# A change to a kernel

A Trainium2 kernel in Tile. Each change is traced through the code before it is run; then its result is given, and at the end why.

## The inputs

From the reference program:

~~~python
kernel_name = 'mk_adaln_d1_jaxref_r4_9b2dc8'
~~~

The reference program's inputs, by name, type and shape:

~~~text
L0_attn_x: float32 [4, 512, 512]
L0_attn_ln1_g: float32 [512]
L0_attn_ln1_b: float32 [512]
L0_attn_ln2_g: float32 [512]
L0_attn_ln2_b: float32 [512]
L0_attn_tm_decay: float32 [512]
L0_attn_tm_first: float32 [512]
L0_attn_tm_mk: float32 [1, 1, 512]
L0_attn_tm_mv: float32 [1, 1, 512]
L0_attn_tm_mr: float32 [1, 1, 512]
L0_attn_Wk: float32 [512, 512]
L0_attn_Wv: float32 [512, 512]
L0_attn_Wr: float32 [512, 512]
L0_attn_Wo: float32 [512, 512]
L0_attn_cm_mk: float32 [1, 1, 512]
L0_attn_cm_mr: float32 [1, 1, 512]
L0_attn_Wkey: float32 [2048, 512]
L0_attn_Wval: float32 [512, 2048]
L0_attn_Wcr: float32 [512, 512]
L0_ffn_Wsh_up: float32 [2, 512, 256]
L0_ffn_Wsh_down: float32 [2, 256, 512]
L0_ffn_Wrt_up: float32 [16, 512, 256]
L0_ffn_Wrt_down: float32 [16, 256, 512]
L0_ffn_W_router: float32 [512, 16]
L0_c: float32 [4, 512]
L0_wmod: float32 [512, 3072]
~~~

## The kernel

This version passes the check below. Parts that the changes do not touch are left out, as marked.

~~~python
from contextlib import ExitStack
import concourse.bass as bass
import concourse.tile as tile
from concourse import mybir
from concourse.masks import make_identity
from concourse._compat import with_exitstack
F32 = mybir.dt.float32
I32 = mybir.dt.int32
AF = mybir.ActivationFunctionType
ALU = mybir.AluOpType
AX = mybir.AxisListType
P = 128
B, T, H = 4, 512, 512
NT = T // P
NK = H // P
FF = 4 * H
NF = FF // P
NG = FF // H
D = 256
ND = D // P
E_SH, E_RT = 2, 16
TOP = 2
N = B * T
NTT = B * NT
N_SLOT = (TOP * N - E_RT) // P + E_RT
ROWS = N_SLOT * P
N_FIRST = 41
N_SURE = TOP * (B - 1) * T // P
EPS = 1e-5
N_ROW_TILES = 64
N_WARM = 6
AHEAD = 3
NEG = -1e38
(LN1_G, LN1_B, LN2_G, LN2_B, FIRST, MK, MV, MR, CK, CR) = range(10)
(SA, CA, GA, SB, CB, GB) = range(6)
@with_exitstack
def adaln_block(
    ctx: ExitStack,
    tc: tile.TileContext,
    x: bass.AP,
    c_t: bass.AP,
    w_mod: bass.AP,
    vecs: bass.AP,
    wk_t: bass.AP,
    wv_t: bass.AP,
    wr_t: bass.AP,
    wo_t: bass.AP,
    wkey_t: bass.AP,
    wval_t: bass.AP,
    wcr_t: bass.AP,
    sh_up: bass.AP,
    sh_down: bass.AP,
    rt_up: bass.AP,
    rt_down: bass.AP,
    w_router: bass.AP,
    out: bass.AP,
):
    tc_guard = tc.manual_schedule(engines={getattr(mybir.EngineType, e) for e in ("PE", "DVE", "Activation", "Pool", "SP")})
    ctx.enter_context(tc_guard)
    nc = tc.nc
    SMALL = dict(allow_small_or_imprecise_dtypes=True)
    const = ctx.enter_context(tc.tile_pool(name="const", bufs=1))
    wpool = ctx.enter_context(tc.tile_pool(name="w", bufs=8))
    tpool = ctx.enter_context(tc.tile_pool(name="t", bufs=N_ROW_TILES))
    stat = ctx.enter_context(tc.tile_pool(name="stat", bufs=8))
    dram = ctx.enter_context(tc.tile_pool(name="dram", bufs=1, space=bass.MemoryType.DRAM))
    psum = ctx.enter_context(tc.tile_pool(name="psum", bufs=4, space=bass.MemoryType.PSUM))
    def bank(name, tag="ps"):
        return psum.tile([P, 512], F32, tag=tag, name=name)
    def row_tile(name, shape=(P, H)):
        return tpool.tile(list(shape), F32, tag="t", name=name)
    def w_tile(name):
        return wpool.tile([P, NK, H], F32, tag="w", name=name)
    def load_w(src, name, parts=1):
        w = w_tile(name)
        n = NK // parts
        rows = src.rearrange("(k p) o -> p k o", p=P)
        for i in range(parts):
            nc.sync.dma_start(w[:, i * n : (i + 1) * n, :], rows[:, i * n : (i + 1) * n, :])
        return w
    def load_mod(i, parts=1):
        return load_w(w_mod[:, i * H : (i + 1) * H], f"wmod_{i}", parts)
    def load_x(b, t, name):
        xt = row_tile(name)
        nc.sync.dma_start(xt, x[b, t * P : (t + 1) * P, :])
        return xt
    cs = const.tile([P, NK, B], F32, tag="cs", name="cs")
    nc.sync.dma_start(cs, c_t)
    vec = const.tile([P, 10, NK], F32, tag="vec", name="vec")
    nc.sync.dma_start(vec, vecs)
    x1s = [None] * B
    x1s[0] = [load_x(0, t, f"x_0_{t}") for t in range(NT)]
    wm = {CA: load_mod(CA, parts=4), SA: load_mod(SA, parts=4)}
    wk, wv = load_w(wk_t, "wk"), load_w(wv_t, "wv")
    x1s[1] = [load_x(1, t, f"x_1_{t}") for t in range(NT)]
    wr, wo = load_w(wr_t, "wr"), load_w(wo_t, "wo")
    ident = const.tile([P, P], F32, tag="ident", name="ident")
    make_identity(nc, ident)
    minus_half = const.tile([P, 1], F32, tag="mhalf", name="minus_half")
    nc.gpsimd.memset(minus_half, -0.5)
    ones = const.tile([P, H], F32, tag="ones", name="ones")
    nc.gpsimd.memset(ones, 1.0)
    cs_wide = const.tile([P, NK, 32], F32, tag="cs_wide", name="cs_wide")
    nc.gpsimd.memset(cs_wide, 0.0)
    csig = const.tile([P, NK, B], F32, tag="csig", name="csig")
    nc.scalar.activation(csig, cs, AF.Sigmoid)
    nc.vector.tensor_mul(cs, cs, csig)
    nc.vector.tensor_copy(cs_wide[:, :, :B], cs)
    warm = bank("ps_warm", "acc")
    for i in range(N_WARM):
        nc.tensor.matmul(warm, ident, ones, start=(i == 0), stop=(i == N_WARM - 1))
    mod_d = dram.tile([6, B, H], F32, tag="mod", name="mod_d")
    def mod_products(rows):
        ps = bank(f"ps_mod_{rows[0]}", "acc")
        for k in range(NK):
            for j, i in enumerate(rows):
                nc.tensor.matmul(
                    ps[32 * j : 32 * (j + 1), :],
                    cs_wide[:, k, :],
                    wm[i][:, k, :],
                    start=(k == 0),
                    stop=(k == NK - 1),
                    tile_position=(0, 32 * j),
                )
        return ps
    def mod_rows(rows, ps):
        row = row_tile(f"row_{rows[0]}")
        n_gates = sum(i in (GA, GB) for i in rows)
        if n_gates:
            at = slice(0, 32 * n_gates)
            mag = row_tile(f"mag_{rows[0]}")
            nc.scalar.activation(mag[at, :], ps[at, :], AF.Abs, scale=2.0)
            nc.vector.tensor_scalar(row[at, :], ps[at, :], 0.0, 0.5, ALU.is_ge, ALU.subtract)
            nc.vector.scalar_tensor_tensor(row[at, :], mag[at, :], 0.5, row[at, :], ALU.max, ALU.mult)
        for j, i in enumerate(rows):
            at = slice(32 * j, 32 * j + B)
            if i in (CA, CB):
                nc.scalar.activation(row[at, :], ps[at, :], AF.Identity, bias=ones[at, 0:1])
            elif i in (SA, SB):
                nc.scalar.activation(row[at, :], ps[at, :], AF.Copy)
            nc.sync.dma_start(mod_d[i], row[at, :])
    def spread(i, b):
        t = row_tile(f"mod_{i}_{b}")
        nc.sync.dma_start(t, mod_d[i, b : b + 1, :].broadcast_to([P, H]))
        return t
    def spread_first(i):
        ps = bank(f"ps_first_{i}", "ps")
        if i == CA:
            nc.tensor.matmul(ps, ones[0:1, :P], ones[0:1, :], start=True, stop=False)
        for k in range(NK):
            nc.tensor.matmul(
                ps, cs[:, k, 0:1].broadcast_to([P, P]), wm[i][:, k, :], start=(k == 0 and i != CA), stop=(k == NK - 1)
            )
        return ps
    def statistics(src, name):
        st = stat.tile([P, 6], F32, tag="st", name=f"st_{name}")
        nc.vector.bn_stats(st, src)
        mv = stat.tile([P, 2], F32, tag="mv", name=f"mv_{name}")
        nc.vector.bn_aggr(mv, st)
        rstd = stat.tile([P, 1], F32, tag="rstd", name=f"rstd_{name}")
        nc.vector.tensor_scalar(rstd, mv[:, 1:2], EPS, None, ALU.add)
        nc.gpsimd.tensor_tensor(rstd, rstd, minus_half, ALU.pow)
        return mv, rstd
    def modulated(dst, src, s, gain, bias):
        mv, rstd = s
        nc.vector.scalar_tensor_tensor(dst, src, mv[:, 0:1], gain, ALU.subtract, ALU.mult)
        nc.vector.scalar_tensor_tensor(dst, dst, rstd, bias, ALU.mult, ALU.add)
    def shift_of(s, name):
        mv, rstd = s
        nm = stat.tile([P, 1], F32, tag="nm", name=f"nm_{name}")
        nc.vector.scalar_tensor_tensor(nm, mv[:, 0:1], -1.0, rstd, ALU.mult, ALU.mult)
        return nm
    def normed(src, s, name):
        mv, rstd = s
        nm = shift_of(s, name)
        n = row_tile(f"xn_{name}")
        nc.scalar.activation(n, src, AF.Identity, scale=rstd, bias=nm)
        return n
    def turned(xn, k, name, tag):
        ps = bank(f"ps_t_{name}_{k}", tag)
        for t in range(NT):
            nc.tensor.transpose(ps[:, t * P : (t + 1) * P], xn[t][:, k * P : (k + 1) * P], ident)
        return ps
    def affine(ps, k, gain, bias, name):
        hT = row_tile(f"hT_{name}_{k}", (P, T))
        nc.scalar.activation(hT, ps, AF.Identity, scale=vec[:, gain, k : k + 1], bias=vec[:, bias, k : k + 1])
        return hT
    def mixed(hT, k, m, name, late=None):
        t = row_tile(f"mix_{name}_{m}_{k}", (P, T))
        nc.scalar.activation(t, hT, AF.Copy, scale=vec[:, m, k : k + 1])
        if m == MR:
            u = row_tile(f"shift_{name}_{m}_{k}", (P, T))
            nc.scalar.activation(u, hT, AF.Copy, scale=inv[:, m - MK, k : k + 1])
            nc.gpsimd.tensor_add(t[:, 1:], t[:, 1:], u[:, : T - 1])
        else:
            def shifted():
                nc.vector.scalar_tensor_tensor(
                    t[:, 1:], hT[:, : T - 1], inv[:, m - MK, k : k + 1], t[:, 1:], ALU.mult, ALU.add
                )
            shifted() if late is None else late.append(shifted)
        return t
    time_mixes, channel_mixes = [None] * B, [None] * B
    gate_sums = {}
    spreads = {}
    early = {}
    def time_loads(b):
        if x1s[b] is None:
            x1s[b] = [load_x(b, t, f"x_{b}_{t}") for t in range(NT)]
        spreads[b] = spread(CA, b), spread(SA, b)
    def mix_steps(xn, gain, bias, mixes, out, name, tag):
        ps = turned(xn, 0, name, tag)
        late = []
        yield
        for k in range(NK):
            ready, late = late, []
            nc.scalar.activation(
                ps, ps, AF.Identity, scale=vec[:, gain, k : k + 1], bias=vec[:, bias, k : k + 1]
            )
            for m in mixes:
                out[m].append(mixed(ps, k, m, name, late))
            if k + 1 < NK:
                ps = turned(xn, k + 1, name, tag)
            for shifted in ready:
                shifted()
            yield
        for shifted in late:
            shifted()
    def time_front(b):
        xt = x1s[b]
        ca, sa = spreads.pop(b)
        s0, s1, xn = {}, {}, {}
        def a(t):
            s0[t] = early[b][t] if b in early else statistics(xt[t], f"ln0_{b}_{t}")
        def m(t):
            modulated(xt[t], xt[t], s0[t], ca, sa)
            s1[t] = statistics(xt[t], f"ln1_{b}_{t}")
        def n(t):
            xn[t] = normed(xt[t], s1[t], f"ln1_{b}_{t}")
# ... lines 239 to 254 left out
        yield from mix_steps(xn, LN1_G, LN1_B, (MK, MV, MR), time_mixes[b], f"ln1_{b}", "acc")
    def channel_front(b, tag):
        xt = x1s[b]
        s, xn = {}, {}
        for half in (0, 2, 4):
            for t in (half, half + 1):
                if t < NT:
                    s[t] = statistics(xt[t], f"ln2_{b}_{t}")
                if t >= 2:
                    xn[t - 2] = normed(xt[t - 2], s[t - 2], f"ln2_{b}_{t - 2}")
            yield
        channel_mixes[b] = {i: [] for i in (CK, CR)}
        yield from mix_steps(xn, LN2_G, LN2_B, (CK, CR), channel_mixes[b], f"ln2_{b}", tag)
# ... lines 268 to 285 left out
    def project(w, acts, m, ps):
        for k in range(NK):
            nc.tensor.matmul(ps, w[:, k, m * P : (m + 1) * P], acts[k], start=(k == 0), stop=(k == NK - 1))
    def project_tokens(w, acts, t, ps):
        for k in range(NK):
            nc.tensor.matmul(ps, acts[k][:, t * P : (t + 1) * P], w[:, k, :], start=(k == 0), stop=(k == NK - 1))
    rws = [None] * B
    pend = []
    def flush():
        while pend:
            pend.pop(0)()
    def exponents(b, m, ps_k):
        p, e1, e2 = (row_tile(f"{n}_{b}_{m}", (P, T)) for n in ("p", "e1", "e2"))
        nc.scalar.activation(e2, ps_k, AF.Relu, scale=-1.0, bias=over[:, 1, m : m + 1])
        nc.scalar.activation(e1, ps_k, AF.Relu, bias=over[:, 0, m : m + 1])
        nc.scalar.activation(e2, e2, AF.Exp, scale=-1.0)
        nc.scalar.activation(e1, e1, AF.Exp, scale=-1.0)
        nc.scalar.activation(e1, e1, AF.Copy, scale=0.0)
        return p, e1, e2
    def fraction(b, m, ps_v, p, e1, e2):
        av = row_tile(f"av_{b}_{m}", (P, T))
        nc.gpsimd.tensor_add(p, e1, e2)
        nc.vector.tensor_mul(av, e2, ps_v)
        nc.gpsimd.tensor_add(av, av, e1)
        return p, av
    def gated(b, m, ps_r, p, e2):
        er = row_tile(f"er_{b}_{m}", (P, T))
        nc.scalar.activation(er, ps_r, AF.Exp, scale=-1.0)
        def divide():
            nc.vector.scalar_tensor_tensor(p, er, 1.0, p, ALU.add, ALU.mult)
            nc.vector.reciprocal(p, p)
            nc.gpsimd.tensor_mul(e2, e2, p)
        pend.append(divide)
        rws[b].append(e2)
    def k_step(b, m):
        ps = bank(f"ps_k_{b}_{m}")
        project(wk, time_mixes[b][MK], m, ps)
        yield
        out = exponents(b, m, ps)
        flush()
        return out
    def v_step(b, m, st, tag="ps"):
        ps = bank(f"ps_v_{b}_{m}", tag)
        project(wv, time_mixes[b][MV], m, ps)
        yield
        out = fraction(b, m, ps, *st)
        flush()
        return out
    def r_step(b, m, st):
        ps = bank(f"ps_r_{b}_{m}")
        project(wr, time_mixes[b][MR], m, ps)
        yield
        gated(b, m, ps, *st)
    def o_steps(b):
        flush()
        for t in range(NT):
            ps = bank(f"ps_o_{b}_{t}", "acc")
            project_tokens(wo, rws[b], t, ps)
            nc.vector.tensor_add(x1s[b][t], x1s[b][t], ps)
            yield
        rws[b] = None
    def time_first():
# ... lines 348 to 370 left out
        for k in range(NK):
            hTs.append(affine(turns[k], k, LN1_G, LN1_B, f"ln1_{b}"))
            mx[MK].append(mixed(hTs[k], k, MK, f"ln1_{b}"))
            for m in range(NK):
                nc.tensor.matmul(
                    kps[m], wk[:, k, m * P : (m + 1) * P], mx[MK][k], start=(k == 0), stop=(k == NK - 1)
                )
        for m in (MV, MR):
            for k in range(NK):
                mx[m].append(mixed(hTs[k], k, m, f"ln1_{b}"))
        yield
        sts = [exponents(b, m, kps[m]) for m in range(2)]
        for m in range(NK):
            st = yield from v_step(b, m, sts[m], "acc")
            if m + 2 < NK:
                sts.append(exponents(b, m + 2, kps[m + 2]))
            yield from r_step(b, m, st)
            if m == 0:
# ... lines 389 to 393 left out
        ps = mod_products(rows)
# ... lines 395 to 397 left out
    def time_mix(b):
        rws[b] = []
        if 1 < b < B - 1:
            time_loads(b + 1)
        for m in range(NK):
            st = yield from k_step(b, m)
            st = yield from v_step(b, m, st)
            yield from r_step(b, m, st)
            if m == 0 and b > 1:
                yield from o_steps(b - 1)
        time_mixes[b] = None
    h3_d = dram.tile([N, H], F32, tag="h3_d", name="h3_d")
    h3s = [None] * B
    HT, NF2 = T // 2, NF // 2
    N_PAIR = NF2 // 2
    (A11, S2, S1, A12, S3, S4, A22) = range(7)
    keys_d = dram.tile([N_PAIR, P, 7 * H], F32, tag="keys_d", name="keys_d")
    keys = {}
    def load_keys(b, p):
        lo = wpool.tile([P, 4, H], F32, tag="w", name=f"keys_{b}_{p}_lo")
        hi = wpool.tile([P, 4, H], F32, tag="w", name=f"keys_{b}_{p}_hi")
        blocks = [lo[:, i, :] for i in range(4)] + [hi[:, i, :] for i in range(3)]
        keys[b, p] = [t.rearrange("p (k f) -> p k f", k=NK // 2) for t in blocks]
        if b == 0:
            for i, f, h in ((A11, 0, 0), (A12, 0, 1), (S3, 1, 0), (A22, 1, 1)):
                at = f * (FF // 2) + p * HT
                rows = wkey_t[h * HT : (h + 1) * HT, at : at + HT]
                nc.sync.dma_start(keys[b, p][i], rows.rearrange("(k p) f -> p k f", p=P))
        else:
            nc.sync.dma_start(lo, keys_d[p, :, : 4 * H].rearrange("p (i o) -> p i o", i=4))
            nc.sync.dma_start(hi[:, :3, :], keys_d[p, :, 4 * H :].rearrange("p (i o) -> p i o", i=3))
        return lo, hi
    loaded = {}
    def key_sums(p):
        k = keys[0, p]
        nc.vector.tensor_add(k[S1], k[S3], k[A22])
        nc.vector.tensor_sub(k[S2], k[S1], k[A11])
        nc.vector.tensor_sub(k[S3], k[A11], k[S3])
        nc.vector.tensor_sub(k[S4], k[A12], k[S2])
    def keep_keys(p):
        lo, hi = loaded.pop(p)
        nc.sync.dma_start(keys_d[p, :, : 4 * H].rearrange("p (i o) -> p i o", i=4), lo)
        nc.sync.dma_start(keys_d[p, :, 4 * H :].rearrange("p (i o) -> p i o", i=3), hi[:, :3, :])
    (Q11, Q12, Q21, Q22, T1, T2, T3, T4) = range(8)
    sums_d = dram.tile([4, P, NF2 * HT], F32, tag="sums_d", name="sums_d")
    quarters = {}
    def load_quarter(b, q):
        w = wpool.tile([P, NF2, HT], F32, tag="w", name=f"wval_{b}_{q}")
        if q >= T1:
            nc.sync.dma_start(w, sums_d[q - T1].rearrange("p (k o) -> p k o", k=NF2))
        else:
            i, j = divmod(q, 2)
            rows = wval_t[i * (FF // 2) : (i + 1) * (FF // 2), j * HT : (j + 1) * HT]
            nc.sync.dma_start(w, rows.rearrange("(k p) o -> p k o", p=P))
        return w
    def value_sums():
        def load(n):
            t = [row_tile(f"wsum_{n}_{q}", (P, 2, HT)) for q in range(4)]
            for q in range(4):
                i, j = divmod(q, 2)
                at = i * (FF // 2) + n * 2 * P
                rows = wval_t[at : at + 2 * P, j * HT : (j + 1) * HT]
                nc.sync.dma_start(t[q], rows.rearrange("(k p) o -> p k o", p=P))
            return t
        def store(n, t):
            at = slice(n * 2 * HT, (n + 1) * 2 * HT)
            for i, q in ((T1, Q11), (T3, Q12), (T2, Q22), (T4, Q21)):
                nc.sync.dma_start(sums_d[i - T1, :, at].rearrange("p (k o) -> p k o", k=2), t[q])
# ... lines 466 to 468 left out
        for n in range(N_PAIR):
            t = ahead.pop(0)
            nc.vector.tensor_sub(t[Q11], t[Q12], t[Q11])
            nc.vector.tensor_sub(t[Q12], t[Q22], t[Q12])
# ... lines 473 to 477 left out
            if n + 2 < N_PAIR:
                ahead.append(load(n + 2))
            yield
        store(*done)
    def front_and_sums():
# ... lines 483 to 491 left out
        t = wpool.tile([P, 4, NK // 2, HT], F32, tag="w", name="wcr_sums")
# ... lines 493 to 498 left out
    def channel_mix(b):
        xk, xr = channel_mixes[b][CK], channel_mixes[b][CR]
        x1, ga = x1s[b], gas.pop(b)
        B11, B12, B21, B22 = [
            [xk[i * NK // 2 + k][:, j * HT : (j + 1) * HT] for k in range(NK // 2)] for i in range(2) for j in range(2)
        ]
        terms = {}
        def key_terms(n):
            name, one, other = (("T1", B12, B11), ("T3", B22, B12), ("T2", B22, "T1"), ("T4", B21, "T2"))[n]
            t = row_tile(f"{name}_{b}", (P, NK // 2, HT))
            terms[name] = [t[:, k, :] for k in range(NK // 2)]
            for k in range(NK // 2):
                nc.vector.tensor_sub(terms[name][k], one[k], terms.get(other, other)[k] if isinstance(other, str) else other[k])
        def copied(name, ps):
            t = row_tile(f"{name}_{b}")
            nc.scalar.activation(t, ps, AF.Copy)
            return t
        def gate_product(ps, acts, w, fresh):
            for k in range(NK // 2):
                for j in range(2):
                    nc.tensor.matmul(
                        ps[:, j * HT : (j + 1) * HT],
                        acts[k][:, j * P : (j + 1) * P],
                        w[:, k, :],
                        start=(fresh and k == 0 and j == 0),
                        stop=(k == NK // 2 - 1 and j == 1),
                        skip_group_check=True,
                    )
        def gate_block(i, j):
            return wcr[:, i * NK // 2 : (i + 1) * NK // 2, j * HT : (j + 1) * HT]
        srs = {}
        def gate(i, j, v, out):
            nc.scalar.activation(out, v, AF.Sigmoid)
            both = out.rearrange("p (t o) -> p t o", t=2)
            row = ga[:, None, j * HT : (j + 1) * HT].broadcast_to([P, 2, HT])
            nc.gpsimd.tensor_tensor(both, both, row, ALU.mult)
            srs[i, j] = out
        flush()
        left = gate_sums.pop(b)
        xres = [load_x(b, t, f"xr_{b}_{t}") for t in range(NT)]
        X = bank(f"ps_gx_{b}", "acc")
        gate_product(X, left["A11"], gate_block(0, 0), True)
        g1 = copied("g1", X)
        Y = bank(f"ps_gy_{b}", "acc")
# ... lines 543 to 546 left out
        Z = bank(f"ps_gz_{b}", "acc")
# ... lines 548 to 565 left out
        def late():
            gate_product(Y, left["A22"], wct["T4"], False)
            nc.vector.tensor_add(g1, g1, Y)
            gate(1, 0, g1, g1)
        order_of = (Q11, T2, T1, Q21, T3, Q22, T4)
        def get(n):
            if n < len(order_of) and (b, order_of[n]) not in quarters:
                quarters[b, order_of[n]] = load_quarter(b, order_of[n])
        a11, a12, a21, a22 = ([None] * N_PAIR for _ in range(4))
        def key_product(ps, w, acts, fresh):
            for c in range(2):
                for k in range(NK // 2):
                    nc.tensor.matmul(
                        ps[:, c * HT : (c + 1) * HT],
                        w[:, k, c * P : (c + 1) * P],
                        acts[k],
                        start=(fresh and c == 0 and k == 0),
                        stop=(c == 1 and k == NK // 2 - 1),
                        skip_group_check=True,
                    )
        def silu(v, name, engine):
            s = row_tile(f"{name}_{b}")
            nc.scalar.activation(s, v, AF.Sigmoid)
            engine.tensor_mul(s, s, v)
            return s.rearrange("p (c t) -> p c t", c=2)
        def last_product(p, k, Y, c1):
            def do():
                key_product(Y, k[A22], terms["T4"], False)
                nc.vector.tensor_add(c1, c1, Y)
                a12[p] = silu(c1, f"a12_{p}", nc.vector)
                nc.vector.tensor_add(a21[p], a21[p], a22[p])
            return do
        for p in range(N_PAIR):
            k = keys.pop((b, p))
            X = bank(f"ps_kx_{b}_{p}", "acc")
            key_product(X, k[A11], B11, True)
            c1 = copied(f"kc1_{p}", X)
            late()
            if p + 1 < N_PAIR:
                loaded[p + 1] = load_keys(b, p + 1)
            else:
                get(0), get(1)
            Y = bank(f"ps_ky_{b}_{p}", "acc")
# ... lines 609 to 612 left out
            Z = bank(f"ps_kz_{b}_{p}", "acc")
# ... lines 614 to 633 left out
        def product(q, acts, ps, fresh, done=None, mid=None):
            w = quarters.pop((b, q))
            for half in range(2):
                pairs = range(half * N_PAIR // 2, (half + 1) * N_PAIR // 2)
# ... lines 638 to 655 left out
        def minus(dst, one, other):
            return lambda p: nc.vector.tensor_sub(dst[p], one[p], other[p])
        def result(i, j, part):
            sr = srs[i, j]
            nc.vector.tensor_mul(sr, sr, part)
            for t in range(2):
                x = x1[2 * i + t][:, j * HT : (j + 1) * HT]
                nc.vector.tensor_add(x, x, sr[:, t * HT : (t + 1) * HT])
        X = bank(f"ps_x_{b}", "acc")
# ... lines 665 to 667 left out
        Y = bank(f"ps_y_{b}", "acc")
# ... lines 669 to 672 left out
        Z = bank(f"ps_z_{b}", "acc")
# ... lines 674 to 694 left out
    def slots_by(b):
        return (TOP * (b + 1) * T - E_RT) // P + E_RT
    gates = const.tile([P, TOP, NTT], F32, tag="gates", name="gates")
    picks = [const.tile([P, NTT, E_RT], F32, tag=f"pick_{i}", name=f"pick_{i}") for i in range(TOP)]
    sums = const.tile([P, NTT + 1, E_RT], F32, tag="sums", name="sums")
    begun = const.tile([P, B + 1, E_RT], F32, tag="begun", name="begun")
    base = const.tile([P, B + 1], F32, tag="base", name="base")
    off_last = const.tile([P, E_RT], F32, tag="off_last", name="off_last")
    pos_i = const.tile([P, TOP, NTT], I32, tag="pos_i", name="pos_i")
    token_sum = const.tile([N_SLOT, P], F32, tag="token_sum", name="token_sum")
    token = const.tile([P, N_SLOT], I32, tag="token", name="token")
    behind = const.tile([1, N_SLOT], F32, tag="behind", name="behind")
    expert = [const.tile([1, n], I32, tag=f"expert_{n}", name=f"expert_{n}") for n in (N_SURE, N_SLOT)]
    used = const.tile([1, 1], I32, tag="used", name="used")
    def small(name, n, dtype=F32):
        return stat.tile([P, n], dtype, tag=name, name=name, bufs=1)
    def table(name, n=NT):
        return stat.tile([P, n, E_RT], F32, tag=name, name=name, bufs=1)
    def channel_back(b):
# ... lines 714 to 717 left out
        def pause(n):
            for _ in range(n if last else 0):
                yield
        def m(t):
            xn[t] = row_tile(f"h3r_{b}_{t}")
            modulated(xn[t], xt[t], s[t], cb, sb)
        def store(t):
            nc.sync.dma_start(h3_d[(b * NT + t) * P : (b * NT + t + 1) * P, :], xn[t])
        h3s[b] = []
        def chunk(k, ps):
            h = row_tile(f"h3_{b}_{k}", (P, T))
            if last and k % 2:
                nc.vector.tensor_copy(h, ps)
            else:
                nc.scalar.activation(h, ps, AF.Copy)
            h3s[b].append(h)
        for t in range(NT):
            s[t] = statistics(xt[t], f"ln3_{b}_{t}")
# ... lines 736 to 745 left out
        if last:
# ... lines 747 to 754 left out
            yield
        else:
            for half in (0, 2):
                pss = [turned(xn, k, f"ln3_{b}", "ps") for k in (half, half + 1)]
# ... lines 759 to 762 left out
        ps = bank(f"ps_l_{b}")
# ... lines 764 to 776 left out
        tiles = slice(b * NT, (b + 1) * NT)
        def widened(t):
            return t[:, :, None].broadcast_to(wide)
        def each(t):
            return t[:, None, :].broadcast_to(wide)
# ... lines 782 to 811 left out
        W = NT * E_RT
# ... lines 813 to 833 left out
        if b == 0:
            nc.vector.scalar_tensor_tensor(place, each(off), float(P), place, ALU.mult, ALU.add)
            nc.vector.tensor_copy(off_last, off)
        else:
            step, ge = small("step", E_RT), table("ge")
            nc.vector.tensor_sub(step, off, off_last)
# ... lines 840 to 845 left out
        pos = stat.tile([P, TOP, NT], F32, tag="pos", name=f"pos_{b}", bufs=1)
# ... lines 847 to 849 left out
        part = stat.tile([P, TOP, NT], I32, tag="part", name=f"part_{b}", bufs=1)
        slot_of, row_of = (stat.tile([P, TOP, NT], F32, tag=n, name=f"{n}_{b}", bufs=1) for n in ("slot_of", "row_of"))
# ... lines 852 to 876 left out
        if last:
# ... lines 878 to 887 left out
            yield
        else:
            ps = bank(f"ps_rows_{b}")
            for i in range(TOP):
# ... lines 892 to 900 left out
            if b == 0:
                nc.vector.tensor_copy(token_sum, ps[:N_SLOT, :P])
            else:
                nc.vector.tensor_add(token_sum, ps[:N_SLOT, :P], token_sum)
        nc.vector.tensor_scalar(ends[0:1, :], ends[0:1, :], base[0:1, b : b + 1], None, ALU.add)
        half = N_SLOT // 2 + 1
        tab, count = row_tile(f"behind_{b}", (1, half, E_RT)), row_tile(f"count_{b}", (1, N_SLOT))
        for lo in (0, half):
# ... lines 909 to 915 left out
            )
            nc.vector.tensor_reduce((count if b else behind)[:, lo:hi], tab[:, : hi - lo], AX.X, ALU.add)
        if b:
            nc.vector.tensor_add(behind, behind, count)
# ... lines 920 to 925 left out
        else:
            nc.vector.tensor_reduce(base[:, b + 1 : b + 2], begun[:, b + 1, :], AX.X, ALU.add)
            begun_rows[b + 1] = const.tile([P, E_RT], F32, tag=f"begun_rows_{b + 1}", name=f"begun_rows_{b + 1}")
# ... lines 929 to 934 left out
    y_d = dram.tile([ROWS, H], F32, tag="y_d", name="y_d")
    def clear_rest():
        zero = row_tile("zero")
        nc.gpsimd.memset(zero, 0.0)
        for s in range(N_FIRST, N_SLOT):
            nc.sync.dma_start(y_d[s * P : (s + 1) * P, :], zero)
    def expert_tile(name):
        w = wpool.tile([P, NK * D + ND * H], F32, tag="w", name=name)
        wu = w[:, : NK * D].rearrange("p (k d) -> p k d", k=NK)
        wd = w[:, NK * D :].rearrange("p (k h) -> p k h", k=ND)
        return wu, wd
    def load_shared(e):
        wu, wd = expert_tile(f"wsh_{e}")
        nc.sync.dma_start(wu, sh_up[e].rearrange("(k p) d -> p k d", p=P))
        nc.sync.dma_start(wd, sh_down[e].rearrange("(k p) h -> p k h", p=P))
        return wu, wd
    def shared_up(b, halves=False):
        mids[b] = []
        for wu, _ in shared:
            for m in range(ND):
# ... lines 955 to 962 left out
                nc.scalar.activation(act, ps, AF.Gelu)
                mids[b].append(act)
                if not halves:
                    yield
        h3s[b] = None
    def down_products(b, t, ps, js):
        for j in js:
            nc.tensor.matmul(
                ps,
                mids[b][j][:, t * P : (t + 1) * P],
                shared[j // ND][1][:, j % ND, :],
                start=(j == 0),
                stop=(j == len(mids[b]) - 1),
            )
    def scaled_onto(b, t, part):
        add = row_tile(f"add_{b}_{t}")
        nc.vector.tensor_mul(add, part, gbs[b])
        nc.vector.tensor_add(x1s[b][t], x1s[b][t], add)
    def down_bank(b, t):
        return bank(f"ps_down_sh_{b}_{t}", "acc")
    def shared_down(b, halves=False):
        for t in range(NT):
            ps = down_bank(b, t)
            if halves:
                down_products(b, t, ps, (0, 1))
                yield
                down_products(b, t, ps, (2, 3))
                yield
            else:
                down_products(b, t, ps, range(4))
            scaled_onto(b, t, ps)
            if not halves:
                yield
    def fetch_weights(s):
        e = nc.sync.value_load(expert[s >= N_SURE][0:1, s : s + 1], min_val=0, max_val=E_RT - 1)
        wu, wd = expert_tile(f"wrt_{s}")
        nc.sync.dma_start(wu, rt_up[bass.ds(e, 1)].rearrange("o (k p) d -> p (o k) d", p=P))
        nc.sync.dma_start(wd, rt_down[bass.ds(e, 1)].rearrange("o (k p) h -> p (o k) h", p=P))
        return wu, wd
    def fetch_rows(s):
        xg = row_tile(f"xg_{s}")
        nc.gpsimd.indirect_dma_start(
            out=xg,
            out_offset=None,
            in_=h3_d,
            in_offset=bass.IndirectOffsetOnAxis(ap=token[:, s : s + 1], axis=0),
        )
        return xg
    def fetch(s):
        return (fetch_rows(s), *fetch_weights(s))
    def turn(s, xg, wu, wd):
        ps = bank(f"ps_xt_{s}")
        for k in range(NK):
            nc.tensor.transpose(ps[:, k * P : (k + 1) * P], xg[:, k * P : (k + 1) * P], ident)
        xt = row_tile(f"xt_{s}", (P, NK, P))
        nc.vector.tensor_copy(xt.rearrange("p k t -> p (k t)"), ps)
        return s, xt, wu, wd
    def up(s, xt, wu, wd):
        ps = bank(f"ps_up_{s}")
        for k in range(NK):
            nc.tensor.matmul(ps[:, :D], xt[:, k, :], wu[:, k, :], start=(k == 0), stop=(k == NK - 1))
        act = row_tile(f"act_{s}", (P, D))
        nc.scalar.activation(act, ps[:, :D], AF.Gelu)
        return s, act, wd
    def turn_mid(s, act, wd):
        ps = bank(f"ps_at_{s}", "acc")
        for j in range(ND):
            nc.tensor.transpose(ps[:, j * P : (j + 1) * P], act[:, j * P : (j + 1) * P], ident)
        at = row_tile(f"at_{s}", (P, ND, P))
        nc.vector.tensor_copy(at.rearrange("p k t -> p (k t)"), ps[:, : ND * P])
        return s, at, wd
    def down(s, at, wd):
        ps = bank(f"ps_down_{s}", "acc")
        for j in range(ND):
            nc.tensor.matmul(ps, at[:, j, :], wd[:, j, :], start=(j == 0), stop=(j == ND - 1))
        y = row_tile(f"y_{s}")
        nc.scalar.activation(y, ps, AF.Copy)
        return s, y
    def keep(s, y):
        nc.sync.dma_start(y_d[s * P : (s + 1) * P, :], y)
    def slots(lo, hi, ready=None):
        steps = [turn, up, turn_mid, down, keep]
        flight = [None] * len(steps)
        ready = ready or [fetch(s) for s in range(lo, lo + AHEAD)]
        for s in range(lo, hi + len(steps) - 1):
            args = (s, *ready.pop(0)) if s < hi else None
            for i, step in enumerate(steps):
                done = step(*args) if args is not None else None
                args, flight[i] = flight[i], done
            if s + AHEAD < hi:
                ready.append(fetch(s + AHEAD))
            yield s
    got = {}
    def gather(b, t):
        n = b * NT + t
        got[b, t] = []
        for c in range(TOP):
            y = row_tile(f"y_{c}_{n}")
            nc.gpsimd.indirect_dma_start(
                out=y,
                out_offset=None,
                in_=y_d[: slots_by(b) * P, :],
                in_offset=bass.IndirectOffsetOnAxis(ap=pos_i[:, c, n : n + 1], axis=0),
            )
            got[b, t].append(y)
    def gates_of(b, t):
        n = b * NT + t
        return [gates[:, c, n : n + 1] for c in range(TOP)]
    def routed(b, t, engine=None):
        g0, g1 = gates_of(b, t)
        y0, y1 = got.pop((b, t))
        if engine is nc.vector:
            nc.vector.tensor_scalar(y1, y1, g1, None, ALU.mult)
        else:
            nc.scalar.activation(y1, y1, AF.Copy, scale=g1)
        nc.vector.scalar_tensor_tensor(y0, y0, g0, y1, ALU.mult, ALU.add)
        scaled_onto(b, t, y0)
    def store_out(b, t):
        nc.sync.dma_start(out[b, t * P : (t + 1) * P, :], x1s[b][t])
    def weave(main, back, plan=()):
        plan = iter(plan)
        for _ in main:
            for _ in range(next(plan, 1)):
                next(back, None)
    def drain(back):
        for _ in back:
            pass
    def chained(*parts):
        for p in parts:
            yield from p()
    inv = const.tile([P, 5, NK], F32, tag="inv", name="inv")
    nc.vector.tensor_scalar(inv, vec[:, MK : CR + 1, :], -1.0, 1.0, ALU.mult, ALU.add)
    over = const.tile([P, 2, NK], F32, tag="over", name="over")
    nc.vector.tensor_scalar(over[:, 0, :], vec[:, FIRST, :], -NEG, None, ALU.add)
    nc.vector.tensor_scalar(over[:, 1, :], vec[:, FIRST, :], -1.0, NEG, ALU.mult, ALU.add)
    first = time_first()
    next(first)
    order = const.tile([P, E_RT], F32, tag="order", name="order")
    nc.gpsimd.iota(order, pattern=[[-1, E_RT]], base=E_RT, channel_multiplier=0, **SMALL)
    ramp = const.tile([P, P], F32, tag="ramp", name="ramp")
    nc.gpsimd.iota(ramp, pattern=[[1, P]], base=0, channel_multiplier=0, **SMALL)
    number = const.tile([P, NTT], F32, tag="number", name="number")
    nc.gpsimd.iota(number, pattern=[[P, NTT]], base=0, channel_multiplier=1, **SMALL)
    nc.gpsimd.memset(sums[:, 0, :], 0.0)
    nc.gpsimd.memset(begun[:, 0, :], 0.0)
    nc.gpsimd.memset(base[:, 0:1], 0.0)
    ahead = const.tile([P, P], F32, tag="ahead", name="ahead")
    nc.gpsimd.affine_select(
        ahead, ones[:, :P], pattern=[[1, P]], base=0, channel_multiplier=-1, compare_op=ALU.is_gt, fill=0.0
    )
    square = [P, E_RT, E_RT]
    upto = const.tile(square, F32, tag="upto", name="upto")
    nc.gpsimd.affine_select(
        upto,
        ones[:, 0:1, None].broadcast_to(square),
        pattern=[[1, E_RT], [-1, E_RT]],
        base=0,
        channel_multiplier=0,
        compare_op=ALU.is_ge,
        fill=0.0,
    )
    router = const.tile([P, NK, 32], F32, tag="router", name="router")
    nc.gpsimd.memset(router, 0.0)
    back = time_front(1)
    for _ in range(4):
        next(back)
    weave(first, back, (1, 1, 1, 1, 0, 0, 0))
    drain(back)
    for b in range(1, B):
        if b + 1 < B:
            back = chained(lambda: time_front(b + 1))
        else:
            wcr = load_w(wcr_t, "wcr")
            loaded[0] = load_keys(0, 0)
            back = front_and_sums()
            gas[0] = spread(GA, 0)
        weave(time_mix(b), back, (2, 2, 1, 2) if b == 1 else ())
        drain(back)
    nc.sync.dma_start(router[:, :, :E_RT], w_router.rearrange("(k p) e -> p k e", p=P))
    for b in range(B):
        parts = []
        if b + 1 < B:
            parts.append(lambda: channel_front(b + 1, "ps"))
        if b >= 1:
            parts.append(lambda: channel_back(b - 1))
        if b + 1 < B:
            parts.append(lambda: gate_terms(b + 1))
        back = chained(*parts)
        plan = {0: [1] * 3 + [0] * 16, B - 1: [1] * 4 + [0, 0, 1] * 4}
        weave(channel_mix(b), back, plan.get(b, ()))
        drain(back)
        if b == 0:
            clear_rest()
    shared = [load_shared(e) for e in range(E_SH)]
    gbs = [spread(GB, b) for b in range(B)]
    mids = [None] * B
    weights = [fetch_weights(s) for s in range(AHEAD)]
    cover = [(shared_up, 0), (shared_up, 1), (shared_down, 0)]
    back = channel_back(B - 1)
    weave(chained(*[lambda f=f, b=b: f(b, True) for f, b in cover]), back)
    drain(back)
    ready = [(fetch_rows(s), *weights[s]) for s in range(AHEAD)]
    groups = chained(lambda: shared_down(1), lambda: shared_up(2))
    last_ups = shared_up(B - 1)
    at = [slots_by(b) + 5 for b in range(B - 1)]
    for s in slots(0, N_FIRST, ready):
        if s >= slots_by(0) - 1 and (s - slots_by(0)) % 2:
            next(groups, None)
        for b in range(B - 2):
            if 0 <= s - at[b] < NT:
                gather(b, s - at[b])
            if 0 <= s - at[b] - 2 < NT:
                routed(b, s - at[b] - 2)
            if 0 <= s - at[b] - 3 < NT:
                store_out(b, s - at[b] - 3)
        if s >= slots_by(B - 2) + 4:
            for t in range(2):
                gather(B - 2, 2 * (s - slots_by(B - 2) - 4) + t)
        if s >= N_FIRST:
            next(last_ups)
    drain(groups)
    drain(last_ups)
    for t in range(NT):
        routed(B - 2, t, nc.vector)
    n_used = nc.values_load(used[0:1, 0:1], min_val=0, max_val=N_SLOT)
    with tc.If(n_used > N_FIRST):
        drain(slots(N_FIRST, N_SLOT))
    for t in range(NT):
        gather(B - 1, t)
    for b in (B - 2, B - 1):
        for t in range(NT if b < B - 1 else NT - 1):
            ps = down_bank(b, t)
            down_products(b, t, ps, range(4))
            scaled_onto(b, t, ps)
            store_out(b, t)
            if b < B - 1:
                routed(B - 1, t)
    last = x1s[B - 1][NT - 1]
    for at in (slice(0, HT), slice(HT, H)):
        ps = bank(f"ps_last_{at.start}", "acc")
        for j in range(4):
            nc.tensor.matmul(
                ps[:, :HT],
                mids[B - 1][j][:, (NT - 1) * P :],
                shared[j // ND][1][:, j % ND, at],
                start=(j == 0),
                stop=(j == 3),
            )
        add = row_tile(f"add_last_{at.start}", (P, HT))
        nc.vector.tensor_mul(add, ps[:, :HT], gbs[B - 1][:, at])
        nc.vector.tensor_add(last[:, at], last[:, at], add)
        nc.sync.dma_start(out[B - 1, (NT - 1) * P :, at], last[:, at])
_VECS = ["ln1_g", "ln1_b", "ln2_g", "ln2_b", "tm_first", "tm_mk", "tm_mv", "tm_mr", "cm_mk", "cm_mr"]
def kernel(**inputs):
    import numpy as _np
    import concourse.bacc as _bacc
    import concourse.tile as _tile
    from concourse import mybir as _mybir
    from concourse.bass_utils import run_bass_kernel_spmd as _run
    a = {k: _np.asarray(v) for k, v in inputs.items()}
    vecs = _np.stack([a[f"L0_attn_{n}"].reshape(NK, P) for n in _VECS])
    laid = {
        "x": a["L0_attn_x"],
        "c_t": a["L0_c"].reshape(B, NK, P).transpose(2, 1, 0),
        "w_mod": a["L0_wmod"],
        "vecs": vecs.transpose(2, 0, 1),
        "wk_t": a["L0_attn_Wk"].T,
        "wv_t": a["L0_attn_Wv"].T,
        "wr_t": a["L0_attn_Wr"].T,
        "wo_t": a["L0_attn_Wo"].T,
        "wkey_t": a["L0_attn_Wkey"].T,
        "wval_t": a["L0_attn_Wval"].T,
        "wcr_t": a["L0_attn_Wcr"].T,
        "sh_up": a["L0_ffn_Wsh_up"],
        "sh_down": a["L0_ffn_Wsh_down"],
        "rt_up": a["L0_ffn_Wrt_up"],
        "rt_down": a["L0_ffn_Wrt_down"],
        "w_router": a["L0_ffn_W_router"],
    }
    nc = _bacc.Bacc("TRN2", target_bir_lowering=False, num_devices=1)
    arrays, args = {}, []
    for name, v in laid.items():
        v = _np.ascontiguousarray(v)
        arrays[f"in_{name}_dram"] = v
        dt = _mybir.dt.from_np(v.dtype)
        args.append(nc.dram_tensor(f"in_{name}_dram", v.shape, dt, kind="ExternalInput").ap())
    args.append(nc.dram_tensor("out_0_dram", (B, T, H), F32, kind="ExternalOutput").ap())
    with _tile.TileContext(nc) as tc:
        adaln_block(tc, *args)
    r = _run(nc, [arrays], core_ids=[0])
    return r.results[0]["out_0_dram"]
~~~

## The check

Each version is built for the chip and then run in the instruction-level simulator with its race detector on. The run must end, and the outputs must be finite and agree with the reference within bounds. A version can fail by a data race, a semaphore race, a deadlock, NaN or inf, wrong values, a read of memory that it has not written, or a refusal by the build. The simulator fills memory that was never written with NaN and refuses most reads of bytes that still belong to an earlier tile. Tile gives a tile its slot at its first write; tiles of one tag take their slots in the order in which the code first writes them, while other ready work may be reordered; a deadlock over slots is found when the kernel is built.

## Change 1, to the kernel above

~~~diff
--- before.py
+++ after.py
@@ -1182,21 +1182,23 @@
             next(last_ups)
     drain(groups)
     drain(last_ups)
-    for t in range(NT):
+    for t in range(NT // 2):
         routed(B - 2, t, nc.vector)
     n_used = nc.values_load(used[0:1, 0:1], min_val=0, max_val=N_SLOT)
     with tc.If(n_used > N_FIRST):
         drain(slots(N_FIRST, N_SLOT))
     for t in range(NT):
         gather(B - 1, t)
-    for b in (B - 2, B - 1):
-        for t in range(NT if b < B - 1 else NT - 1):
-            ps = down_bank(b, t)
-            down_products(b, t, ps, range(4))
-            scaled_onto(b, t, ps)
-            store_out(b, t)
-            if b < B - 1:
-                routed(B - 1, t)
+    rest = [(B - 2, t) for t in range(NT // 2, NT)] + [(B - 1, t) for t in range(NT)]
+    routed(*rest.pop(0))
+    for n in range(2 * NT - 1):
+        b, t = B - 2 + n // NT, n % NT
+        ps = down_bank(b, t)
+        down_products(b, t, ps, range(4))
+        scaled_onto(b, t, ps)
+        store_out(b, t)
+        if rest:
+            routed(*rest.pop(0))
     last = x1s[B - 1][NT - 1]
     for at in (slice(0, HT), slice(HT, H)):
         ps = bank(f"ps_last_{at.start}", "acc")
~~~

### Trace

1. The diff, hunk by hunk.
 - `for t in range(NT // 2): routed(B - 2, t, nc.vector)`: two of batch 2's four routed adds stay ahead of `values_load`. It touches `got`, the tag "t" tiles `y_c_n`, `add_2_t` and `x1s[2]`.
 - `rest = [...]` plus `routed(*rest.pop(0))`: six pending adds, the first issued after `gather(B - 1, t)`. These use the default engine, hence `nc.scalar.activation`.
 - The nested loops become `for n in range(2 * NT - 1)` with `b, t = B - 2 + n // NT, n % NT`. It touches "acc" banks, `mids`, `gbs`, `x1s`, `out`, and one `routed` per trip while `rest` lasts.

2. Constants: NT = 4, B = 4, TOP = 2, N = 2048. N_SLOT = (4096 - 16)//128 + 16 = 31 + 16 = 47. slots_by(0) = 1008//128 + 16 = 23, slots_by(1) = 15 + 16 = 31, slots_by(2) = 3056//128 + 16 = 39. N_FIRST = 41, so `slots(0, 41)` yields s = 0..44.

3. Does every `got.pop` find its key exactly once? The line `if s >= slots_by(B - 2) + 4` fires at s = 43 and s = 44, with t = 0, 1 and then 2·1 + 0, 1 = 2, 3. So (2,0)..(2,3) exist before the changed code. (3,0)..(3,3) come from `for t in range(NT): gather(B - 1, t)`, which precedes the first pop of `rest`.
 The head loop pops (2,0) and (2,1). `rest` = (2,2), (2,3), (3,0), (3,1), (3,2), (3,3). One pop precedes the loop, and trips n = 0..4 take five more. Trips 5 and 6 see an empty list and `if rest` skips them. All eight keys are popped once.

4. Is each output row stored only after its routed part? The trips by hand:
 - before the loop: routed (2,2);
 - n = 0: b = 2, t = 0, down, scaled, store (2,0); then routed (2,3);
 - n = 1: store (2,1); then routed (3,0);
 - n = 2: store (2,2), whose routed add was issued before the loop; then routed (3,1);
 - n = 3: store (2,3), routed at n = 0; then routed (3,2);
 - n = 4: b = 3, t = 0, store (3,0), routed at n = 1; then routed (3,3);
 - n = 5: store (3,1), routed at n = 2;
 - n = 6: b = 3, t = 2, store (3,2), routed at n = 3.
 The tail handles (3,3), routed at n = 4. So every store follows both adds in program order, and `store_out` reads the tile they write, so Tile's tracked dependence makes the DMA wait for them. No add is lost and none follows its store. The sum order per element also stays: x1, then routed, then shared.

5. The loop bound: the old loops gave 4 + 3 = 7 trips, and 2·4 - 1 = 7 gives the same pairs. `down_products(b, t, ps, range(4))` indexes `mids[2]` and `mids[3]`. `mids[2]` comes from `shared_up(2)` in `groups` and `mids[3]` from `last_ups`; both are drained before this code. `shared_up` is partly left out, but its position relative to this code is unaltered.

6. New engine for (2,2) and (2,3): the call passes no engine, so `nc.scalar.activation(y1, y1, AF.Copy, scale=g1)` runs with `g1 = gates[:, 1, n : n + 1]`, a [128, 1] SBUF operand. The Trainium skill on ScalarE says the scale may be an immediate or a per-partition pointer operand, so it is legal. n is 10 and 11, within NTT = 16. `gates` is a bufs=1 constant that the gathers' owner, `channel_back`, produced earlier; parts of that are left out, but batch 2's columns were already read by the removed calls at an earlier point. DVE then reads y1 after the ACT write through a tracked dependence. Numerically both paths are y1·g1 in fp32, so no value shift of note arises.

7. Do `y_0_10`, `y_1_10`, `y_0_11`, `y_1_11` survive the `tc.If`? They stay live, since their last readers come after it. The If body runs `slots(41, 47)`, which allocates `xg`, `xt`, `act`, `at`, `y` under the same tag "t". Tile cannot hand out a slot whose tile has unfinished readers, so the danger is starvation rather than overwriting.
 Count of live "t" tiles here: `x1s[2]`, `x1s[3]` 8, `gbs` at most 4, `mids` at most 16 even with batches 0 and 1 counted, pending y 4, giving 32. The body has AHEAD = 3 rows ahead plus one in hand and about one tile per stage, under 12. Even all 6·5 = 30 without any release make 62. The `gather(B - 1)` tiles, 8, follow once the body's tiles have drained through `keep`.
 64 slots therefore suffice: 32 + 8 = 40 plus the few `add` tiles in the final loop. `x1s[0]` and `x1s[1]` were stored by s = 42 at the latest: at[1] = 36, t = 3 at s = 36 + 3 + 3 = 42. Their releases depend only on store DMAs, which nothing here blocks.

8. Could the manual order make a cycle? Pool issues gather(3, 0..3) before the moved adds; those DMAs need free slots, and step 7 leaves at least 20, so they do not wait on routed (2,2). ACT's copies wait only on gather DMAs. DVE's order is routed (2,2), then scaled (2,0), and so on; the first waits on ACT, the second on PE. PE waits only on bank release in tag "acc", 4 buffers: bank n + 4 needs `tensor_mul` of bank n on DVE. DVE at trip n waits on PE's trip n, on ACT's copies and on earlier DMAs. Every edge points backwards in program order, so no cycle exists.

9. Do DRAM accesses collide? The gathers of batch 2 may now be awaited after the If. They read `y_d[: 39 * P]`; the If body's `keep` writes rows of slots 41..46, and `clear_rest` also starts at 41. The ranges are disjoint, so a late gather sees no new writer. Row producers, `keep` of slots up to 38, were issued by s = 42, before the gathers at 43 and 44, and the read is tracked against those writes. `gather(B - 1)` is unmoved.

10. A wait that spans the If: the gather DMAs of (2,2) and (2,3) are issued before it, and ACT and DVE wait after it. Tile generates all semaphores and schedules the If as one unit. The code already carries uncollected work over it: `keep(40)` at s = 44 and `store_out(1, 3)` at s = 42 are DMAs with no reader in between, and `mids[3]` written by ACT is read by PE afterwards. The printed lines show nothing that treats a gather differently, and no semaphore is written by hand.

11. Shadowing: `n`, `b`, `t`, `ps`, `rest` are rebound at block level. The lambdas over `b`, such as `lambda: channel_back(b - 1)`, were drained inside their own loops, and later helpers take b and t as parameters. `last` and `at` are assigned afterwards as before.

12. Weighing: no reader loses its writer, every store follows both adds, slots and banks are ample, and the operands are legal. The riskiest new access is the late read of `y_0_10`..`y_1_11` after the If. The live readers in `routed` hold those slots, and the pool's 64 buffers leave room; the disjoint `y_d` ranges close the DRAM side. The forecast is that the version passes.

Verdict before the run: it passes the check (chance of passing: 90 in 100).

### Result

The version passed the check. It also gave the right result on a Trainium2 chip.

## Why change 1 passed

A near version deadlocked:

~~~text
DeadlockException: Deadlock detected!
Tile ps_at_41_6834 (needed by I-6718, BassTileConditionalBlock from kernel.py::1193) is waiting for a slot of tag 'acc' of pool 'psum' (bufs=4); only 2 of that tag's slots are held (by ps_down_sh_2_0_6694, ps_down_sh_2_1_6699), but this control-flow block can't start until as many are free as its body uses.
If the tiles on a line above must be live at the same time, raise bufs= for their tag or give some of them another tag.
  line 1258, in kernel: with _tile.TileContext(nc) as tc:
~~~

From that version to this one:

~~~diff
--- before.py
+++ after.py
@@ -31,5 +31,4 @@
 N_WARM = 6
 AHEAD = 3
-N_HELD = 2
 NEG = -1e38
 (LN1_G, LN1_B, LN2_G, LN2_B, FIRST, MK, MV, MR, CK, CR) = range(10)
@@ -1184,10 +1183,6 @@
     drain(groups)
     drain(last_ups)
-    for t in range(NT):
+    for t in range(NT // 2):
         routed(B - 2, t, nc.vector)
-    held = []
-    for t in range(N_HELD):
-        held.append(down_bank(B - 2, t))
-        down_products(B - 2, t, held[t], range(4))
     n_used = nc.values_load(used[0:1, 0:1], min_val=0, max_val=N_SLOT)
     with tc.If(n_used > N_FIRST):
@@ -1195,15 +1190,14 @@
     for t in range(NT):
         gather(B - 1, t)
+    rest = [(B - 2, t) for t in range(NT // 2, NT)] + [(B - 1, t) for t in range(NT)]
+    routed(*rest.pop(0))
     for n in range(2 * NT - 1):
         b, t = B - 2 + n // NT, n % NT
-        if n < N_HELD:
-            ps = held[n]
-        else:
-            ps = down_bank(b, t)
-            down_products(b, t, ps, range(4))
+        ps = down_bank(b, t)
+        down_products(b, t, ps, range(4))
         scaled_onto(b, t, ps)
         store_out(b, t)
-        if 0 <= n - N_HELD < NT:
-            routed(B - 1, n - N_HELD)
+        if rest:
+            routed(*rest.pop(0))
     last = x1s[B - 1][NT - 1]
     for at in (slice(0, HT), slice(HT, H)):
~~~

The easiest place to break is `with tc.If(n_used > N_FIRST):`. By the message, the block "can't start until as many are free as its body uses". Its body is `drain(slots(N_FIRST, N_SLOT))`, which takes "acc" banks in `turn_mid` and `down`.

The near version issued `held.append(down_bank(B - 2, t))` and `down_products` for two banks before the If, while their reader `scaled_onto` stood after it. The message names those banks, `ps_down_sh_2_0_6694` and `ps_down_sh_2_1_6699`. Two of `bufs=4` remained and did not suffice. The block waited for banks whose only release came behind it.

In this version `ps = down_bank(b, t)` is first written after the If, and no printed "acc" bank written before it waits for a reader after it: `shared_down` ends in `scaled_onto`, `down` in a copy to `y`, `turn_mid` in a copy to `at`.

What this change does carry across is four "t" tiles, `y_0_10`, `y_1_10`, `y_0_11` and `y_1_11`. With 8 of `x1s`, 4 of `gbs` and up to 16 of `mids` that is 32 of 64. The body writes at most 6 · 5 = 30, so this tag does not keep it from starting. The deciding rule comes from the message; the counts come from the code. The simulator and the chip run both passed.

The trace in hindsight. Step 7 decided it: it set the "t" tiles held over the If, 32, against all 30 of the body, 62 of 64, which satisfies even an all-at-once start. There is a gap: step 8 follows "acc" only through the later trips and never asks which banks are held when the If starts, the point where the near version stopped. Step 10 closes on the absence of a special rule for gathers; the passing runs settle that doubt for this code. The `mids` count in step 7 and the order in step 5 lean on `shared_up`, which is partly left out.

To carry over. When work is moved across a `tc.If`, take each tag of which the body uses no tile written before it, count the tiles written before the `tc.If` whose last use comes after it, and check that the remaining slots cover those that the body uses, at most the tag's `bufs`, since the block starts only when as many are free.
